# A change to a kernel

A Trainium2 kernel in raw Bass. Each change is traced through the code before it is run; then its result is given, and at the end why.

## The inputs

From the reference program:

~~~python
kernel_name = 'mk_lm_tower_d2_tok_ids256_r4_970864'
~~~

The reference program's inputs, by name, type and shape:

~~~text
x: int32 [32, 128]
fside_1S_w_gate: float32 [1, 128]
L0_tok_emb_table: float32 [250001, 64]
L0_tok_fourier_table: float32 [250001, 64]
L0_tok_visit_table: float32 [250001, 24]
L0_tok_w_proj: float32 [64, 88]
L0_tok_b_gate: float32 [1]
L0_ffn_hl_w: float32 [4, 16, 64]
L0_ffn_hl_b: float32 [4, 16]
L0_ffn_wq: float32 [4, 4, 16, 16]
L0_ffn_wk: float32 [4, 16, 16]
L0_ffn_wv: float32 [4, 16, 16]
L0_ffn_gate_w: float32 [4, 4, 64]
L0_ffn_gate_b: float32 [4, 4]
L0_ffn_ln_g: float32 [16]
L0_ffn_ln_b: float32 [16]
L0_ffn_fc1_w: float32 [16, 16]
L0_ffn_fc1_b: float32 [16]
L0_ffn_fc2_w: float32 [16, 16]
L0_ffn_fc2_b: float32 [16]
L0_ffn_fnorm_g: float32 [16]
L0_ffn_fnorm_b: float32 [16]
L0_ffn_fgate_w: float32 [4, 64]
L1_attn_Wk: float32 [64, 64]
L1_attn_Wv: float32 [64, 64]
L1_attn_Wr: float32 [64, 64]
L1_attn_Wo: float32 [64, 64]
L1_attn_Wk_ffn: float32 [64, 256]
L1_attn_Wv_ffn: float32 [256, 64]
L1_attn_Wr_ffn: float32 [64, 64]
L1_attn_g1: float32 [64]
L1_attn_b1: float32 [64]
L1_attn_g2: float32 [64]
L1_attn_b2: float32 [64]
L1_attn_spatial_decay: float32 [64]
L1_attn_spatial_first: float32 [64]
L1_ffn_W1: float32 [64, 256]
L1_ffn_b1: float32 [256]
L1_ffn_Wg: float32 [256, 8]
L1_ffn_bg: float32 [8]
L1_ffn_Wd: float32 [8, 256, 64]
L1_ffn_bd: float32 [8, 64]
~~~

## The kernel

This version passes the check below. Parts that the changes do not touch are left out, as marked.

~~~python
from contextlib import ExitStack
import concourse.bass as bass
from concourse import mybir
ALU = mybir.AluOpType
ACT = mybir.ActivationFunctionType
AX = mybir.AxisListType
F32 = mybir.dt.float32
F16 = mybir.dt.float16
F32R = mybir.dt.float32r
BF16 = mybir.dt.bfloat16
I32 = mybir.dt.int32
U32 = mybir.dt.uint32
P = 128
C = 64
NH = 4
NE = 4
D = C // NH
BANK = 512
LN_EPS = 1e-5
FFN_EPS = 1e-8
FSCALE = 64.0
MASKED = -1e30
NEG = -1e38
MAX_GATE = 0.2
BLEND = 0.8
def tower(nc, a, out, stop_after=4):
    B, S = a["x"].shape
    NT = B
    NP = NT // 2
    T = B * S
    TP = T // 2
    NQ = TP // BANK
    assert S == P and NT % 8 == 0
    EMB = a["L0_tok_emb_table"].shape[1]
    FOUR = a["L0_tok_fourier_table"].shape[1]
    VIS = a["L0_tok_visit_table"].shape[1]
    GEO = FOUR + VIS
    ITEMS = a["L0_tok_emb_table"].shape[0]
    HID = a["L1_ffn_W1"].shape[1]
    EX = a["L1_ffn_Wd"].shape[0]
    GT = 8
    GROUPS = [(g * GT, (g + 1) * GT) for g in range(NT // GT)]
    NG = len(GROUPS)
    STORES = [(0, NP), (NP, NP + GT), (NP + GT, NT - 2), (NT - 2, NT)]
    ctx = ExitStack()
    with ctx:
        def sb(name, shape, dt=F32):
            return ctx.enter_context(nc.sbuf_tensor(name, shape, dt))
        sems = {}
        def sem(name):
            if name not in sems:
                sems[name] = ctx.enter_context(nc.semaphore(name))
            return sems[name]
        ident = sb("ident", [P, P])
        ident2 = sb("ident2", [P, C])
        ident16 = sb("ident16", [P, P], F16)
        x_int = sb("x_int", [NT, P], I32)
        x_f = sb("x_f", [NT, P])
        idx = sb("idx", [P, NT], U32)
        idf = sb("idf", [P, NT])
        valid = sb("valid", [P, NT])
        gate_w = sb("gate_w", [P, EMB + C])
        gate_b = sb("gate_b", [P, 1])
        wproj = sb("wproj", [C, GEO])
        wprojT = sb("wprojT", [GEO, C])
        R1 = sb("R1", [P, 8192])
        R2 = sb("R2", [P, 8192])
        R3 = sb("R3", [P, 8192])
        gate_in = R3[:, 0:NT * P].rearrange("p (t c) -> p t c", t=NT)
        geo_raw = [x[:, 0:NP * GEO].rearrange("p (t c) -> p t c", t=NP) for x in (R2, R1[:, T + T // 2:])]
        geoT = R3[0:GEO, 6144:7168].rearrange("p (z n) -> p z n", z=2)
        glogit = sb("glogit", [P, NT])
        gate = sb("gate", [P, NT])
        h = sb("h", [P, NT, C])
        xc = sb("xc", [P, NT, C])
        sq = sb("sq", [P, NT, C])
        fn = sb("fn", [P, NT, C])
        prod = sq[:, :, :].rearrange("p (t z) c -> p t (z c)", z=2)
        st = [sb(f"st{i}", [P, 8, NT]) for i in range(2)]
        stD = sb("stD", [P, 8, NT * NH])
        F4 = sb("F4", [P, NT, 4 * C], F16)
        F_hi = F4[:, :, C:2 * C]
        F_lo = F4[:, :, 2 * C:3 * C]
        ps = ctx.enter_context(nc.psum_tensor("ps", [P, 8, BANK], F32))
        A_hl = R1[:, 0:T // 2].bitcast(F16)
        M_hh = R1[:, T // 2:T].bitcast(F16)
        M_ll = R1[:, T:T + T // 2].bitcast(F16)
        e32 = R2[:, 0:4096].rearrange("p (u n) -> p u n", u=4)
        eh = R2[:, 4096:6144].bitcast(F16).rearrange("p (u n) -> p u n", u=4)
        el = R2[:, 6144:8192].bitcast(F16).rearrange("p (u n) -> p u n", u=4)
        attT = R3[:, 0:T]
        racc = sb("racc", [P, NT, 4])
        zero16 = sb("zero16", [P, P], F16)
        act_warm = sb("act_warm", [P, 2])
        ident_bf = sb("ident_bf", [P, P], BF16)
        masked = sb("masked", [P, NH, P], BF16)
        own_rows = sb("own_rows", [P, 2 * NH])
        own_head = sb("own_head", [P, NH])
        WCOL = {"hl": 0, "wq0": 128, "wq1": 320, "wq2": 512, "wq3": 704, "wk": 896, "wv": 1088, "fc1": 1216,
                "fc2": 1344, "fg": 1472, "gate0": 1600, "gate1": 1728}
        wn = R3[:, 4096:4096 + 1856]
        WT = sb("WT", [P, 14 * P + 40])
        wT_hl = WT[:, 0:P]
        wT_q = [[WT[:, (1 + 2 * e + par) * P:(2 + 2 * e + par) * P] for par in range(2)] for e in range(NE)]
        wT_k = [WT[:, (9 + par) * P:(10 + par) * P] for par in range(2)]
        wT_v = WT[:, 11 * P:12 * P]
        wT_fc1 = WT[:, 12 * P:13 * P]
        wT_fc2 = WT[:, 13 * P:14 * P]
        wT_fg = WT[:, 14 * P:14 * P + 2 * NH]
        wT_gate = [WT[:, 14 * P + 8 + 16 * c:14 * P + 24 + 16 * c] for c in range(2)]
        cols = sb("cols", [P, 17])
        HL_B, FC1_B, G1, B1, G2, B2, DECAY, FIRST, HID_B, W_COL, U_COL = [*range(9), 10, 11]
        LN_G, LN_B, FC2_B, FG_COL, FB_COL = range(12, 17)
        rows = sb("rows", [P, 8, C])
        FN_G, FN_B, GATE_B, EX_B = range(4)
        sx = sb("sx", [P, NT, C])
        kept = sb("kept", [P, NT, C])
# ... lines 118 to 122 left out
        PT = R1[:, 4096:8192].rearrange("p (z e n) -> p z e n", z=2, e=NE)
        O4 = R2[:, 0:4 * NH * C].rearrange("p (t n) -> p t n", t=4)
        mixed4 = R2[:, 1024:1280].rearrange("p (t c) -> p t c", t=4)
        KZ = sb("KZ", [P, 2, 2 * BANK], F32R)
# ... lines 127 to 146 left out
        WK, WV, WR, WO, WRF = range(5)
# ... lines 148 to 161 left out
        tmp8 = sb("tmp8", [P, NT, EX])
        rank = sb("rank", [P, EX])
        coefT = sb("coefT", [P, 2 * P])
        xp = R3[:, 2 * TP:3 * TP].rearrange("p (t c) -> p t c", c=C)
        block = ctx.enter_context(nc.Block())
        def bc(ap, n):
            return ap.unsqueeze(2).broadcast_to(tuple(ap.shape) + (n,))
        def row(ap, t):
            return ap.unsqueeze(1).broadcast_to((ap.shape[0], t, ap.shape[1]))
        class Chain:
            def __init__(self, eng, name):
                self.eng, self.sem, self.n = eng, sem(name), 0
            def __call__(self, ins):
                self.n += 1
                ins.then_inc(self.sem, 1)
                self.eng.wait_ge(self.sem, self.n)
        NORMS = ("ln2", "mix", "hx", "ln3", "ln5", "ln6")
        TURNS = ("x", "fx", "fo", "x4", "x5", "x6")
        def nth(name):
            return NG + NORMS.index(name) + 1
        def nth_half(name, half):
            return NG + 2 * NORMS.index(name) + half + 1
        def turned(name, q):
            return TURNS.index(name) * NQ + q + 1
        def turned_out(name, q):
            return TURNS.index(name) * (NQ // 2) + q // 2 + 1
        def refined_rstd(dve, ch, s):
            ch(dve.reciprocal(s[:, 2, :], s[:, 5, :]))
            ch(dve.tensor_tensor(s[:, 6, :], s[:, 2, :], s[:, 2, :], ALU.mult))
            ch(dve.tensor_tensor(s[:, 6, :], s[:, 6, :], s[:, 4, :], ALU.mult))
            ch(dve.tensor_scalar(s[:, 6, :], s[:, 6, :], -0.5, 1.5, ALU.mult, ALU.add))
            ch(dve.tensor_tensor(s[:, 2, :], s[:, 2, :], s[:, 6, :], ALU.mult))
        def scaled(dve, dst, x, r, w, name):
            n = x.shape[1]
            for half in (slice(0, n // 2), slice(n // 2, n)):
                dve.tensor_tensor(dst[:, half, :], x[:, half, :], bc(r[:, half], w), ALU.mult).then_inc(sem(name), 1)
        def layer_norm_stats(dve, ch, name, x, s, eps=LN_EPS, w=C, arrives=None):
            xcv = xc[:, :, :].rearrange("p t (n d) -> p (t n) d", d=w)
            sqv = sq[:, :, :].rearrange("p t (n d) -> p (t n) d", d=w)
            if arrives is None:
                last = dve.tensor_reduce(s[:, 0, :], x, AX.X, ALU.add)
            else:
                for q in range(NQ):
                    part = slice(q * x.shape[1] // NQ, (q + 1) * x.shape[1] // NQ)
                    dve.wait_ge(sem(arrives), q + 1)
                    last = dve.tensor_reduce(s[:, 0, part], x[:, part, :], AX.X, ALU.add)
            ch(last)
            ch(dve.tensor_scalar(s[:, 1, :], s[:, 0, :], 1.0 / w, None, ALU.mult))
            groups = x.shape[1]
            halves = [slice(0, groups // 2), slice(groups // 2, groups)]
            for half in halves:
                dve.tensor_tensor(xcv[:, half, :], x[:, half, :], bc(s[:, 1, half], w), ALU.subtract)\
                    .then_inc(sem("ln_centred"), 1)
            for i, half in enumerate(halves):
                dve.wait_ge(sem("ln_squared"), nth_half(name, i))
                last = dve.tensor_reduce(s[:, 3, half], sqv[:, half, :], AX.X, ALU.add)
                ch(last)
            dve.tensor_scalar(s[:, 4, :], s[:, 3, :], 1.0 / w, eps, ALU.mult, ALU.add).then_inc(sem("ln_var"), 1)
            dve.wait_ge(sem("ln_root"), nth(name))
            dve.wait_ge(sem("ln_var"), nth(name))
            refined_rstd(dve, ch, s)
            return xcv
        def ln_act(act, name, s):
            act.activation(act_warm[:, 1:2], act_warm[:, 0:1], ACT.Sqrt)
            for i in range(2):
                ts = slice(i * NT // 2, (i + 1) * NT // 2)
                act.wait_ge(sem("ln_centred"), nth_half(name, i))
                act.activation(sq[:, ts, :], xc[:, ts, :], ACT.Square).then_inc(sem("ln_squared"), 1)
            act.wait_ge(sem("ln_var"), nth(name))
            act.activation(s[:, 5, :], s[:, 4, :], ACT.Sqrt).then_inc(sem("ln_root"), 1)
        HALF = T // 2
        SLOT = HALF // 2
        STEPS = 2 * NT
        U = 4
        SEGMENTS = [(0, 0, 3), (0, 3, STEPS // U), (1, 0, STEPS // U)]
        BEFORE = [(0, 1), (2, 3), ()]
        def iterations(eng, it0, it1, body):
            if it1 - it0 == 1:
                body(it0)
            elif it1 - it0 > 1:
                with eng.Fori(it0, it1) as it:
                    body(it)
        SPLITS = [(A_hl, C), (M_hh, 0), (M_ll, 2 * C)]
        FG = [(m, q) for q in range(NT // 8) for m in range(3)]
        def fg_range(g):
            return GROUPS[g][0] * 3 // GT, GROUPS[g][1] * 3 // GT
        def fT_out(eng, g):
            m, q = FG[g]
            eng.wait_ge(sem("fT_done"), g + 1)
            dst = SPLITS[m][0][:, q * 1024:(q + 1) * 1024]
            src = ps[:, 4 + g % 4, :].bitcast(F16)
            name = f"fT_out{g % 2}"
            if g % 2:
                eng.tensor_copy(dst, src).then_inc(sem(name), 1)
            else:
                eng.activation(dst, src, ACT.Copy).then_inc(sem(name), 1)
        def geo_act(act, g):
            act.wait_ge(sem("geo_transposed"), g + 1)
            if g >= 2:
                act.wait_ge(sem("geo_projected"), g - 1)
            act.activation(geoT[:, g % 2, :], ps[0:GEO, 4 + g % 2, :], ACT.Copy).then_inc(sem("geoT_ready"), 1)
        def geo_dve(dve, g):
            ts = slice(4 * g, 4 * g + 4)
            dve.wait_ge(sem("geo_projected"), g + 1)
            dve.tensor_tensor(gate_in[:, ts, EMB:], ps[:, 6 + g % 2, 0:4 * C].rearrange("p (t c) -> p t c", t=4),
                              bc(valid[:, ts], C), ALU.mult).then_inc(sem("geo_taken"), 1)
        def tokens_act(act, g):
            ts, s = slice(*GROUPS[g]), st[0]
            for i in range(ts.start // 4, ts.stop // 4):
                geo_act(act, i)
            act.wait_ge(sem("glogit_ready"), g + 1)
            act.activation(gate[:, ts], glogit[:, ts], ACT.Exp, scale=-1.0).then_inc(sem("gate_exp"), 1)
            act.activation(act_warm[:, 1:2], act_warm[:, 0:1], ACT.Sqrt)
            act.wait_ge(sem("ln_centred"), g + 1)
            act.activation(sq[:, ts, :], xc[:, ts, :], ACT.Square).then_inc(sem("ln_squared"), 1)
            act.wait_ge(sem("ln_var"), g + 1)
            act.activation(s[:, 5:8:2, ts], s[:, 4:8:2, ts], ACT.Sqrt).then_inc(sem("ln_root"), 1)
            act.wait_ge(sem("f_ready"), g + 1)
            act.activation(F4[:, ts, 0:C], fn[:, ts, :], ACT.Copy, scale=FSCALE).then_inc(sem("f_doubled"), 1)
            act.wait_ge(sem("f_split"), g + 1)
            act.activation(F4[:, ts, 3 * C:], F_lo[:, ts, :], ACT.Copy).then_inc(sem("f_doubled"), 1)
            for i in range(*fg_range(g)):
                if i % 2 == 0:
                    fT_out(act, i)
        def tokens_dve(dve, ch, g):
            ts, s = slice(*GROUPS[g]), st[0]
            for i in range(ts.start // 4, ts.stop // 4):
                geo_dve(dve, i)
            dve.wait_ge(sem("geo_taken"), ts.stop // 4)
            for i in range(ts.start // GT, ts.stop // GT):
                dve.wait_ge(sem(f"gathered{i}"), 16 * 3 * GT)
            n = ts.stop - ts.start
            ch(dve.tensor_tensor(prod[:, 0:n, :], gate_in[:, ts, :], row(gate_w[:, :], n), ALU.mult))
            ch(dve.tensor_reduce(glogit[:, ts], prod[:, 0:n, :], AX.X, ALU.add))
            dve.tensor_scalar(glogit[:, ts], glogit[:, ts], gate_b[:, :], None, ALU.add).then_inc(sem("glogit_ready"), 1)
            dve.wait_ge(sem("gate_exp"), g + 1)
            ch(dve.tensor_scalar(gate[:, ts], gate[:, ts], 1.0, None, ALU.add))
            ch(dve.reciprocal(gate[:, ts], gate[:, ts]))
            ch(dve.scalar_tensor_tensor(gate[:, ts], gate[:, ts], MAX_GATE, valid[:, ts], ALU.mult, ALU.mult))
            ch(dve.tensor_tensor(xc[:, ts, :], gate_in[:, ts, EMB:], bc(gate[:, ts], C), ALU.mult))
            ch(dve.tensor_tensor(h[:, ts, :], xc[:, ts, :], gate_in[:, ts, 0:EMB], ALU.add))
            ch(dve.tensor_reduce(s[:, 0, ts], h[:, ts, :], AX.X, ALU.add))
            ch(dve.tensor_scalar(s[:, 1, ts], s[:, 0, ts], 1.0 / C, None, ALU.mult))
            dve.tensor_tensor(xc[:, ts, :], h[:, ts, :], bc(s[:, 1, ts], C), ALU.subtract).then_inc(sem("ln_centred"), 1)
            dve.wait_ge(sem("ln_squared"), g + 1)
            ch(dve.tensor_reduce(s[:, 6, ts], sq[:, ts, :], AX.X, ALU.add))
            dve.tensor_scalar(s[:, 4, ts], s[:, 6, ts], 1.0 / C, LN_EPS, ALU.mult, ALU.add).then_inc(sem("ln_var"), 1)
            dve.wait_ge(sem("ln_root"), g + 1)
            refined_rstd(dve, ch, s[:, :, ts])
            ch(dve.tensor_tensor(s[:, 6, ts], s[:, 7, ts], s[:, 2, ts], ALU.mult))
            ch(dve.tensor_scalar(s[:, 6, ts], s[:, 6, ts], 1e-12, None, ALU.max))
            ch(dve.reciprocal(s[:, 6, ts], s[:, 6, ts]))
            ch(dve.tensor_tensor(s[:, 6, ts], s[:, 6, ts], s[:, 2, ts], ALU.mult))
            dve.tensor_tensor(fn[:, ts, :], xc[:, ts, :], bc(s[:, 6, ts], C), ALU.mult).then_inc(sem("f_ready"), 1)
            dve.wait_ge(sem("f_ready"), g + 1)
            ch(dve.tensor_scalar(F_hi[:, ts, :], fn[:, ts, :], FSCALE, None, ALU.mult))
            dve.scalar_tensor_tensor(F_lo[:, ts, :], fn[:, ts, :], FSCALE, F_hi[:, ts, :], ALU.mult, ALU.subtract)\
                .then_inc(sem("f_split"), 1)
            for i in range(*fg_range(g)):
                if i % 2:
                    fT_out(dve, i)
        def tokens_pe(pe, g):
            t0, t1 = GROUPS[g]
            if g:
                pe.wait_ge(sem("fT_out0"), fg_range(g)[0] - fg_range(g)[0] // 2)
                pe.wait_ge(sem("fT_out1"), fg_range(g)[0] // 2)
            if g >= 2:
                pe.wait_ge(sem("exp_done"), SEGMENTS[0][2] * U)
            pe.wait_ge(sem(f"gathered{g}"), 16 * 3 * GT)
            for i in range(t0 // 4, t1 // 4):
                for k in range(4):
                    t = 4 * i + k
                    last = pe.transpose(ps[0:GEO, 4 + i % 2, k * P:(k + 1) * P], geo_raw[t // NP][:, t % NP, :],
                                        ident[:, :])
                last.then_inc(sem("geo_transposed"), 1)
            for i in range(t0 // 4, t1 // 4):
                pe.wait_ge(sem("geoT_ready"), i + 1)
                for k in range(4):
                    last = pe.matmul(ps[:, 6 + i % 2, k * C:(k + 1) * C], geoT[:, i % 2, k * P:(k + 1) * P],
                                     wprojT[:, :], start=True, stop=True)
                last.then_inc(sem("geo_projected"), 1)
            pe.wait_ge(sem("f_split"), g + 1)
            pe.wait_ge(sem("f_doubled"), 2 * g + 2)
            pe.wait_ge(sem("geo_taken"), t1 // 4)
            if g == 0:
                pe.wait_ge(sem("ident_ready"), 2)
            for i in range(*fg_range(g)):
                if i >= 4 + fg_range(g)[0]:
                    pe.wait_ge(sem(f"fT_out{i % 2}"), (i - 4) // 2 + 1)
                m, q = FG[i]
                bank = ps[:, 4 + i % 4, :].bitcast(F16)
                for k in range(GT):
                    last = pe.transpose(bank[:, k * P:(k + 1) * P], F4[:, GT * q + k, SPLITS[m][1]:SPLITS[m][1] + P],
                                        ident16[:, :])
                last.then_inc(sem("fT_done"), 1)
        def turn_weights(pe):
            pe.wait_ge(sem("wn_in"), 16 * WN_LOADS)
            def turn(bank, col, name, n, off=0):
                w = WCOL[name] + off
                return pe.transpose(ps[:, bank, col:col + n], wn[0:n, w:w + P], ident[0:n, 0:n])
            turns = [("hl", 0)] + [(f"wq{e}", C * (1 - par)) for e in range(NE) for par in range(2)]\
                + [("wk", C * (1 - par)) for par in range(2)] + [("wv", 0)]
            for i, (name, off) in enumerate(turns):
                last = turn(i // 4, i % 4 * P, name, P, off)
                if i % 4 == 3:
                    last.then_inc(sem("wT_done"), 1)
            turn(3, 0, "fc1", P)
            turn(3, P, "fc2", P)
            turn(3, 2 * P, "fg", 2 * NH)
            turn(3, 2 * P + 8, "gate0", NH * NE)
            turn(3, 2 * P + 24, "gate1", NH * NE).then_inc(sem("wT_done"), 1)
        def attention_act(act):
            for seg, (half, it0, it1) in enumerate(SEGMENTS):
                base = half * STEPS
                for g in BEFORE[seg]:
                    tokens_act(act, g)
                    if g == 0:
                        for i in range(4):
                            n = min(BANK, 14 * P + 40 - i * BANK)
                            act.wait_ge(sem("wT_done"), i + 1)
                            act.activation(WT[:, i * BANK:i * BANK + n], ps[:, i, 0:n], ACT.Copy)\
                                .then_inc(sem("WT_ready"), 1)
                act.activation(act_warm[:, 1:2], act_warm[:, 0:1], ACT.Exp)
                def exponentials(it):
                    for u in range(U):
                        slot = u % 2
                        s_in = ps[:, 4 + 2 * slot:6 + 2 * slot, :]
                        act.wait_ge(sem("scores_done"), it * U + base + u + 1)
                        if slot == 0:
                            act.activation(eh[:, u, :].rearrange("p (b n) -> p b n", b=2), s_in, ACT.Exp,
                                           scale=1.0 / FSCALE ** 2)
                        act.activation(e32[:, u, :].rearrange("p (b n) -> p b n", b=2), s_in, ACT.Exp,
                                       scale=1.0 / FSCALE ** 2,
                                       accum_out=racc[:, bass.ds(it * (U // 2) + u // 2, 1), 2 * half + slot])\
                            .then_inc(sem("exp_done"), 1)
                iterations(act, it0, it1, exponentials)
                if it1 < STEPS // U:
                    continue
                act.wait_ge(sem("att_done"), half + 1)
                act.activation(attT[:, half * HALF:half * HALF + SLOT].rearrange("p (b n) -> p b n", b=2),
                               ps[:, 0:2, :], ACT.Copy).then_inc(sem("att_out_act"), 1)
            act.activation(act_warm[:, 1:2], act_warm[:, 0:1], ACT.Sqrt)
            for q in range(4):
                ts = slice(q * 8, (q + 1) * 8)
                act.wait_ge(sem("fcm_dve"), q + 1)
                act.activation(sq[:, ts, :], xc[:, ts, :], ACT.Square).then_inc(sem("fcm_act"), 1)
            act.wait_ge(sem("fcm_dve"), 8)
            act.activation(st[1][:, 5, :], st[1][:, 4, :], ACT.Sqrt).then_inc(sem("fcm_act"), 1)
        def attention_dve(dve, ch):
            for seg, (half, it0, it1) in enumerate(SEGMENTS):
                base = half * STEPS
                for g in BEFORE[seg]:
                    tokens_dve(dve, ch, g)
                def split(it):
                    for u in range(U):
                        dve.wait_ge(sem("exp_done"), it * U + base + u + 1)
                        if u % 2 == 1:
                            dve.tensor_copy(eh[:, u, :], e32[:, u, :]).then_inc(sem("eh_done"), 1)
                            dve.wait_ge(sem("eh_done"), it * (U // 2) + base // 2 + u // 2 + 1)
                        dve.tensor_tensor(el[:, u, :], e32[:, u, :], eh[:, u, :], ALU.subtract)\
                            .then_inc(sem("e_split"), 1)
# ... lines 423 to 448 left out
        def attention_pe(pe):
            def scores(half, slot, j):
                for c in range(2):
                    col = half * HALF + slot * SLOT + c * BANK
                    lhs = A_hl[:, bass.ds(j * P, P)]
                    pe.matmul(ps[:, 4 + 2 * slot + c, :], lhs, M_hh[:, col:col + BANK], start=True, stop=False)
                    last = pe.matmul(ps[:, 4 + 2 * slot + c, :], lhs, M_ll[:, col:col + BANK], start=False, stop=True)
                last.then_inc(sem("scores_done"), 1)
            def weigh(slot, u, j):
                for part in (eh, el):
                    for c in range(2):
                        pe.matmul(ps[:, 2 * slot + c, :], F4[:, bass.ds(j, 1), C:3 * C].rearrange("p t c -> p (t c)"),
                                  part[:, u, c * BANK:(c + 1) * BANK], start=False, stop=False, skip_group_check=True)
            for seg, (half, it0, it1) in enumerate(SEGMENTS):
                base = half * STEPS
                for g in BEFORE[seg]:
                    tokens_pe(pe, g)
                    if g == 0:
                        turn_weights(pe)
                n = fg_range(max(g for b in BEFORE[:seg + 1] for g in b))[1]
                pe.wait_ge(sem("fT_out0"), n - n // 2)
                pe.wait_ge(sem("fT_out1"), n // 2)
# ... lines 471 to 473 left out
                if it0 == 0:
                    pe.wait_ge(sem("WT_ready"), 4)
                    for c in range(4):
                        pe.matmul(ps[:, c, :], zero16[:, :], M_hh[:, c * BANK:(c + 1) * BANK], start=True, stop=False,
                                  skip_group_check=True)
                for slot in range(2):
                    scores(half, slot, it0 * (U // 2))
                pe.wait_ge(sem("exp_done"), base + it0 * U + 1)
                scores(half, 0, it0 * (U // 2) + 1)
                def steps(it, last=False):
                    for u in range(U):
                        if u == 0 or not last:
                            pe.wait_ge(sem("exp_done"), it * U + base + u + 2)
                            scores(half, (u + 1) % 2, it * (U // 2) + (u + 3) // 2)
                        pe.wait_ge(sem("e_split"), it * U + base + u + 1)
                        weigh(u % 2, u, it * (U // 2) + u // 2)
                iterations(pe, it0, it1 - 1, steps)
                steps(it1 - 1, last=True)
                if it1 < STEPS // U:
                    continue
                for c in range(4):
                    last = pe.matmul(ps[:, c, :], zero16[:, :], M_hh[:, c * BANK:(c + 1) * BANK], start=False,
                                     stop=True, skip_group_check=True)
                last.then_inc(sem("att_done"), 1)
            pe.wait_ge(sem("att_out_act"), 2)
            pe.wait_ge(sem("att_out_dve"), 2)
            for t in range(NT):
                last = pe.matmul(ps[:, t // 8, t % 8 * C:(t % 8 + 1) * C], attT[:, t * P:(t + 1) * P], ident2[:, :],
                                 start=True, stop=True)
                if t % 8 == 7:
                    last.then_inc(sem("att_token"), 1)
        WN_LOADS, COL_LOADS, ROW_LOADS, WL_LOADS = 2 * (1 + NH * (NE + 4) + 1) + NH, 2 + 8 + 12 + 2 + 5 * P // D, 2 * NH + 2, 10 + 4 + 4 + P // EX
        wn_loads, col_loads, row_loads = [], [], []
        def transpose_pairs(pe, src, first_bank, ready):
            for p in range(NP):
                if p % (NP // 2) == 0:
                    pe.wait_ge(sem(ready), 1 + p // (NP // 2))
                last = pe.transpose(ps[:, first_bank + p // 4, p % 4 * P:(p % 4 + 1) * P],
                                    src[:, 2 * p:2 * p + 2, :].rearrange("p t c -> p (t c)"), ident[:, :])
                if p % 4 == 3:
                    last.then_inc(sem("pairs_turned"), 1)
        def project(pe, w, src, name, first_bank):
            for q in range(NQ):
                pe.matmul(ps[:, first_bank + q, :], w, src[:, q * BANK:(q + 1) * BANK], start=True, stop=True)\
                    .then_inc(sem(name), 1)
        def batches(eng, one):
            for b in range(4):
                one(b, b // 2, b, b, 0)
            with eng.Fori(1, NT // 4 - 1) as it:
                for m in range(4):
                    one(it * 4 + m, it * 2 + m // 2, m, None, it)
            for b in range(NT - 4, NT + 3):
                one(b, b // 2, b % 4, b, b // 4)
        def has(n, lo, hi=NT):
            return n is None or lo <= n < hi
        def grouped(n, m, step):
            return m == step and has(n, 4, NT)
# ... lines 531 to 547 left out
        SXT_BANKS = (7, 4, 5, 6)
        def heads_pool(pool):
# ... lines 550 to 560 left out
            last.then_inc(sem("rank_ready"), 1)
            def stage_sxT(p, first=False):
                if not first:
                    pool.wait_ge(sem("q_done"), p * 2)
                pool.tensor_copy(sxs[:, :], sxT[:, bass.ds(p * P, P)]).then_inc(sem("sxs_ready"), 1)
            def spread_keys(b, par, n):
                if n is None or n >= 2:
                    pool.wait_ge(sem("S_done"), (b - 1) * 4)
                for i, part in enumerate((kh, kl)):
                    last = pool.tensor_tensor(KZ[:, par, i * BANK:(i + 1) * BANK].rearrange("p (n t) -> p n t", t=P),
                                              row(part[:, par * P:(par + 1) * P], NH), bc(own_head[:, :], P), ALU.mult)
                last.then_inc(sem("kz_ready"), 1)
            pool.wait_ge(sem("sxT_ready"), 1)
            stage_sxT(0, True)
            pool.wait_ge(sem("sxT_ready"), NQ)
            pool.wait_ge(sem("masks_ready"), 2)
# ... lines 577 to 602 left out
        def heads_pe(pe):
            transpose_pairs(pe, fn, 0, "ln2_done")
            pe.wait_ge(sem("WT_ready"), 4)
            for q in range(NQ):
                pe.wait_ge(sem(f"pairs_out{q % 2}"), turned_out("x", q))
                pe.matmul(ps[:, SXT_BANKS[q], :], wT_hl, xT[:, q * BANK:(q + 1) * BANK], start=True, stop=True)\
                    .then_inc(sem("sxT_done"), 1)
            pe.wait_ge(sem("masks_ready"), 1)
            def project_k(p):
                pe.wait_ge(sem("sxs_ready"), p + 1)
                for par in range(2):
                    pe.matmul(ps[:, 7, par * P:(par + 1) * P], wT_k[par], sxs[:, :], start=True, stop=True)
                pe.transpose(ps[:, 7, 3 * P:4 * P], sxs[:, :], ident[:, :]).then_inc(sem("k_done"), 1)
            def project_v(p):
                pe.matmul(ps[:, 7, 3 * P:4 * P], sxs[:, :], wT_v, start=True, stop=True).then_inc(sem("v_done"), 1)
            def project_q(b, par):
                for e in range(NE):
                    last = pe.matmul(ps[:, 7, e * P:(e + 1) * P], wT_q[e][par], sxs[:, :], start=True, stop=True)
                last.then_inc(sem("q_done"), 1)
            project_k(0)
# ... lines 623 to 628 left out
            def one(b, p, m, n, it):
                par, z = m % 2, m // 2
                for e in range(NE):
# ... lines 632 to 634 left out
                    if has(n, 0):
# ... lines 636 to 641 left out
                        pe.matmul(ps[:, e, :], ident_bf[:, :], masked[:, :, :].rearrange("p n t -> p (n t)"),
                                  start=False, stop=True).then_inc(sem("S_done"), 1)
                    if e == 3 and par == 1 and has(n, 0, NT - 2):
                        if n is not None and n < 3:
# ... lines 646 to 655 left out
                    if has(n, 1, NT + 1):
                        if n is None or 4 * n + e - 5 > 0:
                            pe.wait_ge(sem("PT_out"), b * 4 + e - 5)
                        for g in range(NH):
                            last = pe.transpose(ps[:, 4 + e % 2, g * P:(g + 1) * P], Pb[:, e, g * P:(g + 1) * P],
                                                ident[:, :])
                        last.then_inc(sem("T_done"), 1)
                    if e == 0:
# ... lines 664 to 670 left out
                    if e == 1:
                        if has(n, 2, NT + 2):
# ... lines 673 to 676 left out
                            for g in range(NH):
                                last = pe.matmul(ps[32 * g:32 * g + 32, 6, :], vs[:, (m // 2 + 1) % 2, par, g, :],
                                                 PT[:, par, :, g * P:(g + 1) * P], start=True, stop=True)
                            last.then_inc(sem("AV_done"), 1)
                    if e == 1 and has(n, 3, NT + 3):
# ... lines 682 to 686 left out
                        for c in range(2):
                            last = pe.transpose(ps[:, 7, c * P:(c + 1) * P], Ost[:, (m + 1) % 2, c * P:(c + 1) * P],
                                                ident[:, :])
                        last.then_inc(sem("OT_done"), 1)
                    if e == 2:
# ... lines 692 to 697 left out
                    if e == 3:
                        if has(n, 2, NT + 2):
                            pe.wait_ge(sem("AT_out"), b - 1)
                            for g in range(NE):
                                last = pe.transpose(ps[:, 6, g * P:(g + 1) * P], ATs[:, g * P:(g + 1) * P], ident[:, :])
                            last.then_inc(sem("ATt_done"), 1)
            batches(pe, one)
# ... lines 705 to 716 left out
            def k_out(p, z, b=None, n=0):
                act.wait_ge(sem("k_done"), p + 1)
                if b is not None:
                    act.wait_ge(sem("kz_ready"), b + 2)
                act.activation(kf, ps[:, 7, 0:2 * P], ACT.Copy)
                act.activation(kh[:, :], ps[:, 7, 0:2 * P], ACT.Copy).then_inc(sem("k_out"), 1)
            def v_out(p, z):
                act.wait_ge(sem("v_done"), p + 1)
                act.activation(vs[:, z, :, :, 0:D].rearrange("p a n d -> p (a n) d"),
                               ps[:, 7, 3 * P:4 * P].rearrange("p (g d) -> p g d", d=D), ACT.Copy)\
                    .then_inc(sem("v_out"), 1)
            def q_out(b, par):
                act.wait_ge(sem("q_done"), b + 1)
                act.activation(qs[:, par, :], ps[:, 7, :], ACT.Copy, scale=float(D) ** 0.5)
                act.activation(qf[:, par, :], ps[C:P, 7, :], ACT.Copy, scale=float(D) ** 0.5).then_inc(sem("q_out"), 1)
# ... lines 732 to 767 left out
        def heads_dve(dve, ch):
# ... lines 769 to 780 left out
            def sx_out(p):
                dve.wait_ge(sem("k_done"), p + 1)
                dve.wait_ge(sem("k_out"), p + 1)
                dve.tensor_scalar(kept[:, bass.ds(p * 2, 2), :].rearrange("p t c -> p (t c)"), ps[:, 7, 3 * P:4 * P],
                                  0.0, None, ALU.not_equal)
                dve.tensor_copy(sx[:, bass.ds(p * 2, 2), :].rearrange("p t c -> p (t c)"), ps[:, 7, 3 * P:4 * P])\
                    .then_inc(sem("sx_out"), 1)
            def k_split(p):
                dve.tensor_tensor(kl, kf, kh[:, :], ALU.subtract).then_inc(sem("kl_ready"), 1)
            def q_split(b, par):
                dve.wait_ge(sem("q_out"), b + 1)
                dve.tensor_tensor(qs[C:P, par, :], qf[:, par, :], qs[C:P, par, :], ALU.subtract)\
                    .then_inc(sem("q_split"), 1)
            def gate_shift(g):
                dve.wait_ge(sem("gl_out"), g * 4 + 4)
                dve.wait_ge(sem("mixing"), g * 5 + 1)
                dve.tensor_tensor(gates4[:, :, :], GL4[:, :, :], row(rows[:, GATE_B, 0:NH * NE], 4), ALU.add).then_inc(sem("gate_step"), 1)
                dve.wait_ge(sem("gate_step"), g * 4 + 1)
                dve.tensor_reduce(gm[:, :], gates, AX.X, ALU.max).then_inc(sem("gate_step"), 1)
                dve.wait_ge(sem("gate_step"), g * 4 + 2)
                dve.tensor_tensor(gates, gates, bc(gm[:, :], NE), ALU.subtract).then_inc(sem("gs_shifted"), 1)
            def gate_weights(g):
                dve.wait_ge(sem("gs_exp"), g + 1)
                dve.tensor_reduce(gm[:, :], gates, AX.X, ALU.add).then_inc(sem("gate_step"), 1)
                dve.wait_ge(sem("gate_step"), g * 4 + 3)
                dve.reciprocal(gm[:, :], gm[:, :]).then_inc(sem("gate_step"), 1)
                dve.wait_ge(sem("gate_step"), g * 4 + 4)
                dve.tensor_tensor(gates, gates, bc(gm[:, :], NE), ALU.mult).then_inc(sem("gs_ready"), 1)
# ... lines 809 to 811 left out
            def one(b, p, m, n, it):
                par, z = m % 2, m // 2
                for e in range(NE):
                    if has(n, 0):
                        dve.wait_ge(sem("S_done"), b * 4 + e + 1)
                        dve.tensor_reduce(negmax[:, e, :], ps[:, e, :].rearrange("p (n t) -> p n t", t=P), AX.X,
                                          ALU.max, negate=True).then_inc(sem("max_done"), 1)
                    if e == 1 and has(n, 0, NT - 1):
                        q_split(b + 1, 1 - par)
# ... lines 821 to 886 left out
            def normalised(name, x, done, arrives=None):
                xcv = layer_norm_stats(dve, ch, name, x, stD, FFN_EPS, D, arrives)
                scaled(dve, xcv, xcv, stD[:, 2, :], D, done)
# ... lines 890 to 923 left out
        def tail_pe(pe):
            transpose_pairs(pe, xc, 0, "fx_ready")
            for q in range(NQ):
                pe.wait_ge(sem(f"pairs_out{q % 2}"), turned_out("fx", q))
                pe.matmul(ps[:, 4 + q, :], wT_fc1, xT[:, q * BANK:(q + 1) * BANK], start=True, stop=True)\
                    .then_inc(sem("fc_done"), 1)
            for q in range(NQ):
                pe.wait_ge(sem("hxT_ready"), q + 1)
                pe.matmul(ps[:, q, :], wT_fc2, hxT[:, q * BANK:(q + 1) * BANK], start=True, stop=True)\
                    .then_inc(sem("fc_done"), 1)
            for p in range(NP):
                if p % 4 == 0:
                    pe.wait_ge(sem("hxT_ready"), NQ + p // 4 + 1)
                for i, part in enumerate((hx2T, xT)):
                    last = pe.matmul(ps[:, 4 + p // 4, p % 4 * P:(p % 4 + 1) * P], part[:, p * P:(p + 1) * P],
                                     ident[:, :], start=i == 0, stop=i == 1)
                if p % 4 == 3:
                    last.then_inc(sem("hx_token"), 1)
            transpose_pairs(pe, xc, 0, "fo_ready")
            for p in range(NP):
                if p % 4 == 0:
                    pe.wait_ge(sem(f"pairs_out{p // 4 % 2}"), turned_out("fo", p // 4))
                last = pe.matmul(ps[:, 4, p * 2 * NH:(p + 1) * 2 * NH], xT[:, p * P:(p + 1) * P], wT_fg,
                                 start=True, stop=True)
            last.then_inc(sem("fg_done"), 1)
        def seq(x):
            return x.rearrange("p (b t) -> p b t", t=P)
# ... lines 951 to 963 left out
        def col(i):
            return cols[:, i:i + 1]
        def banks(first):
            return ps[:, first:first + NQ, :].rearrange("p k n -> p (k n)")
        def recurrent_pool(pool):
            pool.wait_ge(sem("fg_done"), 1)
# ... lines 970 to 1026 left out
        def recurrent_dve(dve, ch):
# ... lines 1028 to 1080 left out
            for q in range(NQ):
                ts = slice(q * GT, (q + 1) * GT)
                dve.wait_ge(sem("o_proj"), q + 1)
                last = dve.tensor_tensor(fn[:, ts, :], fn[:, ts, :], ps[:, q, :].rearrange("p (t c) -> p t c", c=C),
# ... lines 1085 to 1090 left out
            def gated(q):
                c = slice(q * BANK, (q + 1) * BANK)
                dve.wait_ge(sem("srfT_ready"), q + 1)
                dve.wait_ge(sem("ff_proj"), q + 1)
                dve.tensor_tensor(gatedT[:, c], srfT[:, c], ps[:, 4 + q, :], ALU.mult).then_inc(sem("gatedT_ready"), 1)
# ... lines 1096 to 1106 left out
            for q in range(NQ):
                ts = slice(q * GT, (q + 1) * GT)
                dve.wait_ge(sem("gated_T"), q + 1)
                last = dve.tensor_tensor(h[:, ts, :], h[:, ts, :], ps[:, q, :].rearrange("p (t c) -> p t c", c=C), ALU.add)
            ch(last)
        def recurrent_pe(pe):
# ... lines 1113 to 1119 left out
            project(pe, w_bd[:, WR, :], hT, "r_proj", 4)
            for p in range(NP):
                if p % 4 == 0:
                    pe.wait_ge(sem("ysT_ready"), p // 4 + 1)
                last = pe.matmul(ps[:, p // 4, p % 4 * P:(p % 4 + 1) * P], P_prev[:, p * P:(p + 1) * P],
                                 w_bd[:, WO, :], start=True, stop=True)
                if p % 4 == 3:
                    last.then_inc(sem("o_proj"), 1)
            transpose_pairs(pe, xc, 4, "x5_ready")
            def forward(q):
                pe.wait_ge(sem("kk_act"), 2 * q + 2)
                pe.wait_ge(sem("kk_dve"), 2 * q + 2)
                pe.wait_ge(sem("srfT_ready"), q + 1)
                for par in range(2):
                    for k in range(2):
                        last = pe.matmul(ps[par * C:(par + 1) * C, 4 + q, :], w_vf[:, k, :],
                                         hidT[:, 2 * par + k, q * BANK:(q + 1) * BANK], start=k == 0, stop=k == 1)
                last.then_inc(sem("ff_proj"), 1)
            for q in range(NQ):
# ... lines 1139 to 1143 left out
                for i in range(4):
                    if q:
                        pe.wait_ge(sem("kk_dve" if i % 2 else "kk_relu"), 2 * (q - 1) + i // 2 + 1)
                    pe.matmul(ps[:, i, :], w_kf[:, i // 2, i % 2 * P:(i % 2 + 1) * P],
                              hT[:, q * BANK:(q + 1) * BANK], start=True, stop=True).then_inc(sem("kk_proj"), 1)
                if q:
                    forward(q - 1)
            forward(NQ - 1)
            for p in range(NP):
                if p % 4 == 0:
                    pe.wait_ge(sem("gatedT_ready"), p // 4 + 1)
                last = pe.transpose(ps[:, p // 4, p % 4 * P:(p % 4 + 1) * P], gatedT[:, p * P:(p + 1) * P], ident[:, :])
                if p % 4 == 3:
                    last.then_inc(sem("gated_T"), 1)
        HID_BANKS = (4, 5, 6, 7, 0, 1)
# ... lines 1159 to 1171 left out
        def experts_dve(dve, ch):
# ... lines 1173 to 1197 left out
            for t in range(NT):
                if t in (4, 8):
                    half = t // 4 - 1
                    ts = slice(half * NP, (half + 1) * NP)
                    dve.wait_ge(sem("bias_done"), half + 1)
                    dve.tensor_tensor(h[:, ts, :], h[:, ts, :],
# ... lines 1204 to 1213 left out
                ch(dve.tensor_reduce(xp[:, t, :], y.rearrange("p (e c) -> p c e", e=EX), AX.X, ALU.add))
                if t + 1 in [t1 for _, t1 in STORES]:
                    ts = slice(*STORES[[t1 for _, t1 in STORES].index(t + 1)])
                    dve.tensor_tensor(h[:, ts, :], h[:, ts, :], xp[:, ts, :], ALU.add).then_inc(sem("h_done"), 1)
        def experts_pe(pe):
            transpose_pairs(pe, fn, 0, "x6_ready")
            def logits(q):
                pe.wait_ge(sem("hid_ready"), 4 * q + 4)
                if q >= 2:
                    pe.wait_ge(sem("lgT_ready"), q - 1)
                for par in range(2):
                    for k in range(2):
                        last = pe.matmul(ps[32 * par:32 * par + 32, 2 + q % 2, :], w_g[:, k, :],
                                         hidT[:, 2 * par + k, q * BANK:(q + 1) * BANK], start=k == 0, stop=k == 1)
                last.then_inc(sem("lgT_done"), 1)
            for q in range(NQ):
# ... lines 1230 to 1233 left out
                for i in range(4):
                    if 4 * q + i >= 6:
                        pe.wait_ge(sem("hid_ready"), 4 * q + i - 5)
                    pe.matmul(ps[:, HID_BANKS[(4 * q + i) % 6], :], w_1[:, i // 2, i % 2 * P:(i % 2 + 1) * P],
                              hT[:, q * BANK:(q + 1) * BANK], start=True, stop=True).then_inc(sem("hid_proj"), 1)
                if q:
                    logits(q - 1)
            logits(NQ - 1)
            picked = ident[0:C, 0:C].rearrange("p (a e) -> p a e", a=2)[:, :, 0:EX]
            for p in range(NP):
                if p % 4 == 0:
                    pe.wait_ge(sem("lgT_ready"), p // 4 + 1)
                last = pe.matmul(ps[:, 4, p * 2 * EX:(p + 1) * 2 * EX], lgT[:, p * P:(p + 1) * P], picked,
                                 start=True, stop=True)
            last.then_inc(sem("lg_done"), 1)
            for t in range(NT):
                if t == 2:
                    pe.wait_ge(sem("lgT_ready"), NQ)
                if t == 4:
                    pe.wait_ge(sem("coef_ready"), 1)
                    for half in range(2):
                        last = pe.transpose(ps[:, 4, half * P:(half + 1) * P],
                                            coef[:, half * NP:(half + 1) * NP, :].rearrange("p t e -> p (t e)"),
                                            ident[:, :])
                    last.then_inc(sem("coefT_done"), 1)
                if t >= 4:
# ... lines 1260 to 1264 left out
                if t in (4, 8):
# ... lines 1266 to 1269 left out
                    for k in range(2):
                        last = pe.matmul(ps[:, 6 + k, :], coefT[:, half * P:(half + 1) * P],
                                         w_bias[:, k * BANK:(k + 1) * BANK], start=True, stop=True)
                    last.then_inc(sem("bias_done"), 1)
        @block.sync
        def _(sp):
# ... lines 1276 to 1280 left out
            def put(r, c, src):
                n, m = src.shape
                sp.dma_start(wn[r:r + n, c:c + m], src).then_inc(sem("wn_in"), 16)
                wn_loads.append(1)
# ... lines 1285 to 1298 left out
            def vector_col(i, src):
                n = src.shape[0]
                for r in range(0, P, n):
                    sp.dma_start(cols[r:r + n, i:i + 1], src.unsqueeze(1)).then_inc(sem("cols_in"), 16)
                    col_loads.append(1)
            def vector_row(i, src):
                n = src.shape[0]
                for r in range(0, C, n):
                    if i == GATE_B and r:
                        break
                    sp.dma_start(rows[:, i, r:r + n], src.unsqueeze(0).partition_broadcast(P))\
                        .then_inc(sem("rows_in"), 16)
                    row_loads.append(1)
# ... lines 1312 to 1327 left out
            if stop_after >= 3:
                sp.wait_ge(sem("wl_zeroed"), 1)
                L = "L1_attn_"
# ... lines 1331 to 1346 left out
            if stop_after == 4:
                for i, (t0, t1) in enumerate(STORES):
                    sp.wait_ge(sem("h_done"), i + 1)
                    sp.dma_start(out[t0:t1].rearrange("b s c -> s b c"), h[:, t0:t1, :]).then_inc(sem("out_stored"), 16)
                sp.wait_ge(sem("out_stored"), 16 * len(STORES))
            else:
# ... lines 1353 to 1356 left out
        def _(pool):
            ch = Chain(pool, "pool_chain")
            ch(pool.memset(ident[:, :], 0.0))
            ch(pool.memset(ident2[:, :], 0.0))
            pool.affine_select(out=ident[:, :], in_=ident[:, :], compare_op=ALU.not_equal, fill=1.0,
                               base=0, pattern=[[-1, P]], channel_multiplier=1).then_inc(sem("ident_ready"), 1)
            ch(pool.affine_select(out=ident2[:, :], in_=ident2[:, :], compare_op=ALU.not_equal, fill=1.0,
# ... lines 1364 to 1367 left out
            ch(pool.memset(zero16[:, :], 0.0))
            pool.tensor_copy(ident16[:, :], ident[:, :]).then_inc(sem("ident_ready"), 1)
            pool.memset(wn[:, :], 0.0).then_inc(sem("wn_zeroed"), 1)
            pool.wait_ge(sem("idx_ready"), 1)
            for t in range(NT):
                where = bass.IndirectOffsetOnAxis(ap=idx[:, t:t + 1], axis=0)
                for table, dst in (("L0_tok_fourier_table", geo_raw[t // NP][:, t % NP, 0:FOUR]),
                                   ("L0_tok_visit_table", geo_raw[t // NP][:, t % NP, FOUR:GEO]),
                                   ("L0_tok_emb_table", gate_in[:, t, 0:EMB])):
                    pool.indirect_dma_start(out=dst, out_offset=None, in_=a[table], in_offset=where)\
                        .then_inc(sem(f"gathered{t // GT}"), 16)
            ch(pool.tensor_copy(ident_bf[:, :], ident[:, :]))
            ch(pool.memset(masked[:, :, :], 0.0))
            ch(pool.affine_select(out=masked[:, :, :], in_=masked[:, :, :], compare_op=ALU.is_ge, fill=MASKED,
# ... lines 1382 to 1415 left out
        def _(dve):
# ... lines 1417 to 1419 left out
            dve.wait_ge(sem("wprojT_done"), 1)
            dve.tensor_copy(wprojT[:, :], ps[0:GEO, 6, 0:C]).then_inc(sem("wprojT_ready"), 1)
            dve.wait_ge(sem("idT_done"), 1)
            dve.tensor_scalar(idx[:, :], ps[:, 7, 0:NT], 0.0, float(ITEMS - 1), ALU.max, ALU.min)\
# ... lines 1424 to 1444 left out
        def _(pe):
            pe.wait_ge(sem("ident_ready"), 1)
            pe.wait_ge(sem("wproj_in"), 16)
            pe.transpose(ps[0:GEO, 6, 0:C], wproj[:, :], ident[0:C, 0:C]).then_inc(sem("wprojT_done"), 1)
            pe.wait_ge(sem("x_f_ready"), 1)
            pe.transpose(ps[:, 7, 0:NT], x_f[:, :], ident[0:NT, 0:NT]).then_inc(sem("idT_done"), 1)
            pe.wait_ge(sem("idx_ready"), 2)
            pe.wait_ge(sem("wprojT_ready"), 1)
# ... lines 1453 to 1464 left out
def kernel(**inputs):
# ... lines 1466 to 1471 left out
    for name in inputs:
        v = _np.ascontiguousarray(inputs[name])
        arrays[f"in_{name}_dram"] = v
        args[name] = nc.dram_tensor(f"in_{name}_dram", v.shape, _mybir.dt.from_np(v.dtype), kind="ExternalInput").ap()
    shape = inputs["x"].shape + (inputs["L0_tok_emb_table"].shape[1],)
    out = nc.dram_tensor("out_dram", shape, _mybir.dt.float32, kind="ExternalOutput").ap()
# ... lines 1478 to 1481 left out
~~~

## The check

Each version is built for the chip and then run in the instruction-level simulator with its race detector on. The run must end, and the outputs must be finite and agree with the reference within bounds. A version can fail by a data race, a semaphore race, a deadlock, NaN or inf, wrong values, a read of memory that it has not written, or a refusal by the build. The simulator fills memory that was never written with NaN and refuses most reads of bytes that still belong to an earlier tile. The race detector takes semaphore waits and drains, with what follows from them, as order. Queue order serves between TensorE's matmuls and transposes, except in the row-tile case below; on another engine it does not order a compute instruction's write after an earlier compute instruction's read, whatever the distance. It also counts as data races, when nothing orders them, two engines on one PSUM bank and 32-partition quadrant, reads included; two matmuls from different row tiles of one tiling mode into one bank and quadrant; and two Pool instructions in which different Q7 cores both read or both write the same 16 partitions, the cores being counted from each operand's start partition. A wait on an engine's compute instruction covers its earlier compute instructions. Most reads of SBUF or PSUM bytes last written under another tensor's name are refused, padding included.

## Change 1, to the kernel above

~~~diff
--- before.py
+++ after.py
@@ -39,7 +39,7 @@
     HID = a["L1_ffn_W1"].shape[1]
     EX = a["L1_ffn_Wd"].shape[0]
     GT = 8
-    GROUPS = [(g * GT, (g + 1) * GT) for g in range(NT // GT)]
+    GROUPS = [(0, GT), (GT, 2 * GT), (2 * GT, NT)]
     NG = len(GROUPS)
     STORES = [(0, NP), (NP, NP + GT), (NP + GT, NT - 2), (NT - 2, NT)]
     ctx = ExitStack()
@@ -234,7 +234,7 @@
         STEPS = 2 * NT
         U = 4
         SEGMENTS = [(0, 0, 3), (0, 3, STEPS // U), (1, 0, STEPS // U)]
-        BEFORE = [(0, 1), (2, 3), ()]
+        BEFORE = [(0, 1), (2,), ()]
         def iterations(eng, it0, it1, body):
             if it1 - it0 == 1:
                 body(it0)
@@ -325,23 +325,28 @@
             if g:
                 pe.wait_ge(sem("fT_out0"), fg_range(g)[0] - fg_range(g)[0] // 2)
                 pe.wait_ge(sem("fT_out1"), fg_range(g)[0] // 2)
-            if g >= 2:
+            if g == 2:
                 pe.wait_ge(sem("exp_done"), SEGMENTS[0][2] * U)
-            pe.wait_ge(sem(f"gathered{g}"), 16 * 3 * GT)
-            for i in range(t0 // 4, t1 // 4):
-                for k in range(4):
-                    t = 4 * i + k
-                    last = pe.transpose(ps[0:GEO, 4 + i % 2, k * P:(k + 1) * P], geo_raw[t // NP][:, t % NP, :],
-                                        ident[:, :])
-                last.then_inc(sem("geo_transposed"), 1)
-            for i in range(t0 // 4, t1 // 4):
-                pe.wait_ge(sem("geoT_ready"), i + 1)
-                for k in range(4):
-                    last = pe.matmul(ps[:, 6 + i % 2, k * C:(k + 1) * C], geoT[:, i % 2, k * P:(k + 1) * P],
-                                     wprojT[:, :], start=True, stop=True)
-                last.then_inc(sem("geo_projected"), 1)
-            pe.wait_ge(sem("f_split"), g + 1)
-            pe.wait_ge(sem("f_doubled"), 2 * g + 2)
+            first = t0 // 4
+            for i in range(first, t1 // 4 + 1):
+                if i < t1 // 4:
+                    if i % (GT // 4) == 0:
+                        pe.wait_ge(sem(f"gathered{4 * i // GT}"), 16 * 3 * GT)
+                    if i >= first + 2:
+                        pe.wait_ge(sem("geoT_ready"), i - 1)
+                    for k in range(4):
+                        t = 4 * i + k
+                        last = pe.transpose(ps[0:GEO, 4 + i % 2, k * P:(k + 1) * P], geo_raw[t // NP][:, t % NP, :],
+                                            ident[:, :])
+                    last.then_inc(sem("geo_transposed"), 1)
+                if i > first:
+                    pe.wait_ge(sem("geoT_ready"), i)
+                    if i >= first + 3:
+                        pe.wait_ge(sem("geo_taken"), i - 2)
+                    for k in range(4):
+                        last = pe.matmul(ps[:, 6 + (i - 1) % 2, k * C:(k + 1) * C],
+                                         geoT[:, (i - 1) % 2, k * P:(k + 1) * P], wprojT[:, :], start=True, stop=True)
+                    last.then_inc(sem("geo_projected"), 1)
             pe.wait_ge(sem("geo_taken"), t1 // 4)
             if g == 0:
                 pe.wait_ge(sem("ident_ready"), 2)
~~~

### Trace

1. The hunks, in order.
   - Hunk 1: `GROUPS` goes from four groups of 8 tiles to (0,8), (8,16), (16,32). `NG` becomes 3, which shifts `nth`, `nth_half` and every loop over `GROUPS[g]`.
   - Hunk 2: `BEFORE` becomes `[(0, 1), (2,), ()]`.
   - Hunk 3, in `tokens_pe`: `g >= 2` becomes `g == 2`. The geo transposes (PSUM banks 4 and 5) and the geo projections (banks 6 and 7) are merged into one skewed loop. New waits go on `gathered*`, `geoT_ready` and `geo_taken`. Two waits are removed and do not reappear: `f_split >= g + 1` and `f_doubled >= 2 * g + 2`.

2. Sizes in hunk 1. `GEO`, `EMB` and so on are unchanged; NT = 32 is used by `fcm_dve` (4 quarters of 8) and is consistent with T = 4096. For g = 2, n = 16. `prod` is `sq` seen as 16 rows of 2C, so `prod[:, 0:16, :]` fills it exactly. Product and reduce go through `ch`, and the `Square` into `sq` waits on `ln_centred`, a later DVE instruction. The product of group 2 overwrites all of `sq`, but the reduce of group 1 over `sq` is already behind a `ch` wait. This fits.

3. Semaphore counts with NG = 3. Each group adds one to each of `ln_centred`, `ln_squared`, `ln_var` and `ln_root`, so they stand at 3 after the groups. `nth("ln2")` = 4 and `nth_half("ln2", 0)` = 4, the next increments. `f_doubled` gets two per group. The counts agree.

4. `fg_range`: g = 0 gives 0..3, g = 1 gives 3..6, g = 2 gives 16*3//8 = 6 to 12. `FG` has 12 entries, q 0..3. All twelve units are covered once. In g = 2, i = 10 and 11 meet `i >= 4 + 6` and wait `fT_out0 >= 4` and `fT_out1 >= 4`. Units 0, 2, 4, 6 and 1, 3, 5, 7 supply those, and units 6 and 7 need only `fT_done` of 7 and 8, already issued. No cycle here.

5. Hunk 2. Segment 1 (iterations 3..16) is preceded by group 2, and `max(...)` over `BEFORE[:2]` is 2, so n = 12 and PE waits `fT_out0 >= 6`, `fT_out1 >= 6`. Before segment 0, n = 6 with waits of 3 and 3. Segment 0 issues 2 + 1 + 8 + 1 = 12 score units, and `exp_done >= 3 * 4 = 12` covers the reads of banks 4 to 7. No excess wait.

6. The skewed geo loop, first group: first = 0, end 2. i = 0 waits `gathered0 >= 384` and transposes into bank 4. i = 1 transposes into bank 5, waits `geoT_ready >= 1` and projects slot 0 into bank 6. i = 2 is past the transposes, waits `geoT_ready >= 2` and projects slot 1 into bank 7. ACT's `geo_act(0)` and `geo_act(1)` need `geo_transposed` 1 and 2 only. It progresses.

7. The same loop in group 2: first = 4, end 8.
   - i = 4 waits `gathered2`, bank 4. i = 5 fills bank 5, then projects unit 4 into bank 6 after `geoT_ready >= 5`.
   - i = 6 waits `gathered3` and `geoT_ready >= 5`, so bank 4 has been copied out. Then `geoT_ready >= 6` and unit 5 into bank 7.
   - i = 7 waits `geoT_ready >= 6` for bank 5. It then waits `geoT_ready >= 7` and `geo_taken >= 5`, which means DVE has read unit 4 out of bank 6, and unit 6 goes there.
   - i = 8 waits `geoT_ready >= 8` and `geo_taken >= 6`, and unit 7 goes to bank 7.
   - ACT's `geo_act(7)` waits `geo_projected >= 6`, supplied by the projection at i = 6. Does that wait circle back? No; PE reaches i = 6 on ACT's unit 5 alone.
   The gather waits match the reads as well. The pipelining is ordered on both rings.

8. Removed waits. What now stands between the writers of `F4` and its transposes? PE reads `F4[:, GT * q + k, SPLITS[m][1]:SPLITS[m][1] + P]`. For g = 0, i = 0 (m = 0, q = 0) this is columns 64 to 191 of tiles 0 to 7, that is F_hi and F_lo. Writers: DVE `tensor_scalar(F_hi[:, ts, :], ...)`, then `scalar_tensor_tensor(F_lo...)` with `f_split`. m = 1 reads columns 0 to 127, which includes `F4[:, ts, 0:C]` by ACT with `f_doubled`. m = 2 reads 128 to 255, which includes ACT's copy at `3 * C:`.

9. Waits remaining before that read in g = 0: `gathered0`, `geoT_ready >= 2`, `geo_taken >= t1 // 4 = 2`, `ident_ready >= 2`. `geo_taken` is raised inside `geo_dve`, the first thing in `tokens_dve`. After it, DVE still does the gate product, the exponential exchange, the centring, the `ln_squared` and `ln_root` exchanges, `f_ready`, and only then F_hi and F_lo. So `geo_taken` covers nothing written to `F4`. `ident_ready` comes from Pool.

10. Could ordering arrive by another path? `fT_out*` waits within the loop start at `i >= 4 + fg_range(g)[0]`, so i = 0, 1, 2 have none. In g = 1, `fT_out0 >= 2` and `fT_out1 >= 1` cover group 0's `F4` writes, not tiles 8 to 15. In g = 2 units 6 to 9 again run without a wait on tiles 16 to 31. PE's engine queue orders nothing against DVE or ACT; the Trainium skill's architecture overview says the engines run in parallel and synchronize only through semaphores. Not closed.

11. Consequence. PE transposes `F4` while DVE and ACT have yet to write it, with no order either way. At g = 0 the bytes are also still unwritten, so the transposes carry NaN fill into bank 4, where `fT_out` reads it. `fT_out` waits `fT_done` only, so nothing stalls and no deadlock results.

12. Remaining: does `weigh` reading `F4` stay ordered? It follows the `fT_out0`/`fT_out1` waits, whose increments come after F4's writes on ACT and DVE, so yes. Lines 471 to 473 of `attention_pe` are left out but come after these transposes.

13. Weighing. The regrouping and skewed loop hold. The transposes of `F4` in `tokens_pe` are unordered with the DVE and ACT writes in all three groups, on every schedule. The same fault also shows as a read of unwritten, NaN-filled bytes in group 0. The fault itself is a pair of accesses that nothing orders, so the forecast is a data race on `F4`, with NaN or an unwritten read as the next likeliest report.

Verdict before the run: it fails with a data race (chance of passing: 2 in 100).

### Result

The version produced NaN or inf.

~~~text
NonfiniteError: ps has 131072 nan elements, 100%
~~~

## Trying a fix

Steps 8 to 11 found this fault. The 131072 elements fit one fp16 bank, 128 by 1024, as `fT_out` reads it from `ps`: 100% NaN because `F4` was still unwritten. The repair must restore both dropped waits, `f_split` and `f_doubled`, before the transposes of `F4`.

~~~diff
--- before.py
+++ after.py
@@ -348,4 +348,6 @@
                                          geoT[:, (i - 1) % 2, k * P:(k + 1) * P], wprojT[:, :], start=True, stop=True)
                     last.then_inc(sem("geo_projected"), 1)
+            pe.wait_ge(sem("f_split"), g + 1)
+            pe.wait_ge(sem("f_doubled"), 2 * g + 2)
             pe.wait_ge(sem("geo_taken"), t1 // 4)
             if g == 0:
~~~

Each group adds one to `f_split` and two to `f_doubled`, so the thresholds reach 3 and 6 for the last group. DVE and ACT raise them needing only geo work that PE has already issued, so no cycle forms. The three groups and the skewed loop stay. The remaining risk is a left-out line that still assumes four groups, or a race the NaN stop hid; neither shows in the printed lines. Chance of passing: 90 in 100.

The patched version passed the check.

The run confirms that the two waits suffice; the patched version was not run on a chip. The patch cures the fault and keeps the three groups and the skewed loop. "must restore both" is too strong: ACT's second `f_doubled` increment follows its `f_split >= g + 1` wait, so `f_doubled` alone carries that order. Besides PE's geo work, DVE waits for the gathers. In the printed lines, ACT also needs PE's turned weights before group 1, and ACT and DVE need the scores of segment 0 before group 2; PE has issued both before these waits. The message names no reader; `fT_out` is the likely one.

## Why change 1 failed

The deciding rule, from the Trainium skill's architecture overview, is that engines run in parallel and synchronize only through semaphores. Before the change, `f_split` and `f_doubled` protected these transposes: together they cover DVE's `F_hi` and `F_lo` and both ACT copies. A chip could be harmed too: PE could transpose stale `F4` bytes (not run).

The trace in hindsight. Steps 8 to 11 reached the cause, and step 11 even said that the transposes "carry NaN fill into bank 4". Step 13 went wrong: it ranked "a pair of accesses that nothing orders" first and put NaN second, assuming without checking that the race detector would speak first.

The printed code showed how likely the NaN was. After `geo_taken`, DVE still needs `gate_exp`, `ln_squared`, `ln_root` and `f_ready` before it writes `F_hi`, while PE needs nothing more from that chain.

Steps 11 and 13 named unwritten bytes for group 0 only, which is true but not the whole extent. In the printed code each group's tiles of `F4` are first written in that group, so tiles 8 to 31 are as unwritten before groups 1 and 2 as tiles 0 to 7 are before group 0; group 0 is only the first to be read. The patched version has the waits in every group.

To carry over. When a change removes waits, list the producers each one covered and check whether a remaining wait counts an increment that is ordered after them. If a read may then reach bytes nobody has yet written, and the writers still have a long chain of waits ahead of them, weigh NaN fill or an unwritten read ahead of the race report.
